# A change to a kernel

A Trainium2 kernel in raw Bass. Each change is traced through the code before it is run; then its result is given, and at the end why.

## The inputs

From the reference program:

~~~python
kernel_name = 'mk_vit_tower_d1_tok_img768_r4_a41bc5'
~~~

The reference program's inputs, by name, type and shape:

~~~text
x: float32 [16, 3, 96, 96]
L0_tok_conv_w: float32 [192, 3, 16, 16]
L0_tok_conv_b: float32 [192]
L0_tok_pos_table: float32 [1024, 192]
L0_attn_w_in: float32 [576, 192]
L0_attn_w_out: float32 [192, 192]
L0_ffn_Wg: float32 [128, 192]
L0_ffn_e_bias: float32 [128]
L0_ffn_W_gate_up: float32 [128, 192, 928]
L0_ffn_W_down: float32 [128, 464, 192]
L0_ffn_Wsg: float32 [192, 928]
L0_ffn_Wsu: float32 [192, 928]
L0_ffn_Wsd: float32 [928, 192]
~~~

## The kernel

This version passes the check below. Parts that the changes do not touch are left out, as marked.

~~~python
from contextlib import ExitStack
import numpy as np
import concourse.bass as bass
from concourse import mybir
F32 = mybir.dt.float32
BF16 = mybir.dt.bfloat16
I32 = mybir.dt.int32
U32 = mybir.dt.uint32
ALU = mybir.AluOpType
ACT = mybir.ActivationFunctionType
AX = mybir.AxisListType
RMAX = bass.bass_isa.ReduceOp.max
IMAGES, CHANNELS, SIDE, PATCH = 16, 3, 96, 16
GRID = SIDE // PATCH
SEQ = GRID * GRID
TOKENS = IMAGES * SEQ
PIXELS = CHANNELS * PATCH * PATCH
PIX_CHUNKS = PIXELS // 128
D = 192
HALF = D // 2
TABLE_SIDE = 32
BUSY_LOAD, BUSY_NORM, BUSY_BATCH, BUSY_NORM2, BUSY_ITEMS = 6, 16, 10, 18, 3
TT = 96
NT = TOKENS // TT
HEADS, HD = 12, 16
HEADS_HALF = HEADS // 2
PAIRS = IMAGES // 2
DVE_PAIRS, POOL_PAIRS = 2, 3
BN_BY_DVE = 3
SLOT = 64
ROW = HEADS * SEQ
REP = 3
GROUPS = HEADS // REP
E, TOPK, CAP, INNER = 128, 6, 192, 464
WIDE = 2 * INNER
DOWN_FULL = 3
DOWN_REST = INNER - DOWN_FULL * 128
KEPT_MAX = TOKENS * TOPK
XROWS = KEPT_MAX + TT
XCOLS = D + 2
ITEMS_MAX = E + KEPT_MAX // (TT + 1)
PASSES_MAX = ITEMS_MAX // 2 + 1
STEPS, LAG = 2 * NT, 2
RANKS_STEP, TABLES_STEP = 2, 4
POOL_STEPS, POOL_AMID, DVE_FROM_TILE = 6, 2, 3
TABLE = ITEMS_MAX + 7
RING = 4
NOWHERE = 65536.0
TAKEN = -1e30
ROUTE_SCALE = 2.5
MAGIC = 12582912.0
QMAX = 127.0
TINY = 1e-8
EPS = 1e-5
C_IDENT = 0
C_BEFORE = 128
C_ONES = 256
C_POS = 384
C_COUNT = C_POS + TOKENS
C_HEADK = C_COUNT + TABLE
C_HEADV = C_HEADK + HEADS_HALF * SEQ
C_INDEX = C_HEADV + REP * SEQ
C_END = C_INDEX + 3
def constants():
    c = np.zeros((128, C_END), np.float32)
    c[:, C_IDENT:C_IDENT + 128] = np.eye(128)
    c[:, C_BEFORE:C_BEFORE + 128] = np.triu(np.ones((128, 128)), 1)
    c[:, C_ONES:C_ONES + 128] = 1
    for t in range(TOKENS):
        down, across = t % SEQ // GRID, t % GRID
        quarter = 2 * (down // (GRID // 2)) + across // (GRID // 2)
        c[SEQ // 4 * quarter + down % (GRID // 2) * (GRID // 2) + across % (GRID // 2), C_POS + t] = 1
    c[SEQ, C_POS:C_POS + TOKENS] = 1
    c[:, C_COUNT:C_COUNT + TABLE] = np.arange(TABLE)
    for p in range(HALF):
        h = p // HD
        c[p, C_HEADK + h * SEQ:C_HEADK + (h + 1) * SEQ] = 1
        c[p, C_HEADV + h % REP * SEQ:C_HEADV + (h % REP + 1) * SEQ] = 1
    c[:, C_INDEX] = np.arange(128)
    c[:, C_INDEX + 2] = np.arange(128) + TOKENS
    return c
def table_steps():
    edges = np.arange(1.0 / TABLE_SIDE, 1.0, 1.0 / TABLE_SIDE, dtype=np.float32)
    at = np.arange(0.0, 1.0 - 1e-6, 1.0 / GRID, dtype=np.float32)
    return [int(v) for v in np.searchsorted(edges, at, side="right")]
def vit_tower(nc, patches, conv_w, conv_b, pos_table, w_in, w_out, w_gate, e_bias,
              w_gate_up, w_down, ws_gate, ws_up, ws_down, consts, out):
    steps = table_steps()
    x_rows = nc.dram_tensor("x_rows", [XROWS, XCOLS], F32).ap()
    sums = [nc.dram_tensor(name, [TOKENS + TT, D], F32).ap() for name in ("sums_even", "sums_odd")]
    with ExitStack() as ctx:
        def sem(name):
            return ctx.enter_context(nc.semaphore(name))
        def keep(name, shape, dt=F32):
            return ctx.enter_context(nc.sbuf_tensor(name, shape, dt))
        cst = keep("cst", [128, C_END])
        ident = cst[:, C_IDENT:C_IDENT + 128]
        before = cst[:, C_BEFORE:C_BEFORE + 128]
        ones = cst[:, C_ONES:C_ONES + 128]
        count = cst[:, C_COUNT:C_COUNT + TABLE]
        ident_b = keep("ident_b", [128, 128], BF16)
        before_b = keep("before_b", [128, 128], BF16)
        ones_b = keep("ones_b", [128, 128], BF16)
        h = keep("h", [TT, NT, D])
        wg = keep("wg", [HALF, 2, E])
        bias = keep("bias", [TT, E])
        sh_gu = keep("sh_gu", [HALF, 2, 2, WIDE])
        sh_d = keep("sh_d", [128, 2, DOWN_FULL + 1, D])
        stat = keep("stat", [TT, NT, 6])
        mv = keep("mv", [TT, NT, 2])
        nrm = keep("nrm", [TT, 4, NT])
        zrow = keep("zrow", [TT, XCOLS])
        am = keep("am", [128, 12])
        gm = keep("gm", [128, 12])
        sc = keep("sc", [128, 40])
        magic = keep("magic", [128, 1])
        minus_magic = keep("minus_magic", [128, 1])
        spare = keep("spare", [1, 1])
        idle = keep("idle", [128, 512], BF16)
        ps = ctx.enter_context(nc.psum_tensor("ps", [128, 8, 512], F32))
        def bank_b(i, n):
            return ps[:, i, 0:n // 2].bitcast(BF16)
        with ExitStack() as part:
            def attn(name, shape, dt=F32):
                return part.enter_context(nc.sbuf_tensor(name, shape, dt))
            xp = attn("xp", [128, NT, PIX_CHUNKS, TT])
            cw = attn("cw", [128, PIX_CHUNKS, D])
            pos = attn("pos", [SEQ + 1, D])
            z = attn("z", [TT, NT, D])
            zT = attn("zT", [HALF, 2, TOKENS])
            wi = attn("wi", [HALF, 2, 3 * D])
            wi_q = attn("wi_q", [HALF, 2, 3 * D])
            wo = attn("wo", [HALF, 2, D])
            wo_q = attn("wo_q", [HALF, 2, D], BF16)
            qkv = attn("qkv", [HALF, 6, TOKENS])
            qk = qkv[:, 0:4, :]
            v_q = attn("v_q", [HALF, 2, TOKENS], BF16)
            v_rep = attn("v_rep", [HALF, 2, IMAGES, REP * SEQ], BF16)
            q_q = attn("q_q", [HALF, 2, IMAGES, SLOT], BF16)
            k_q = attn("k_q", [HALF, 2, TOKENS], BF16)
            k_blk = attn("k_blk", [HALF, 2, IMAGES, HEADS_HALF * SEQ], BF16)
            sums_in = attn("sums_in", [TT, 2, NT, D])
            v_blk = attn("v_blk", [REP * SEQ, IMAGES, D], BF16)
            s = attn("s", [128, PAIRS, ROW])
            row = attn("row", [128, 4, PAIRS * HEADS])
            a_q = attn("a_q", [128, PAIRS, ROW], BF16)
            aT = attn("aT", [REP * SEQ, PAIRS, GROUPS, 2, SLOT], BF16)
            headk_b = attn("headk_b", [HALF, HEADS_HALF * SEQ], BF16)
            headv_b = attn("headv_b", [HALF, REP * SEQ], BF16)
            c_t = attn("c_t", [128, PAIRS, D])
            c_q = attn("c_q", [128, PAIRS, D], BF16)
            cT = attn("cT", [HALF, 2, TOKENS], BF16)
            zq = qk[:, 0:2, :].rearrange("p a (b c) -> p (a b) c", c=D)
            y_t = qk[:, 2:4, :].rearrange("p a (b c) -> p (a b) c", c=D)
            r = sums_in[:, 0, :, :]
            cen = sums_in[:, 1, :, :]
            sq = s[0:TT, 0:3, 0:2 * D].rearrange("p a (b c) -> p a b c", b=2)
            bn = s[0:TT, 4, 0:2 * D].rearrange("p (a c) -> p a c", a=2)
            bn2 = s[0:TT, 5, 0:2 * D].rearrange("p (a c) -> p a c", a=2)
            peak = s[0:TT, 6, 0:2 * D].rearrange("p (a c) -> p a c", a=2)
        def moe(name, shape, dt=F32):
            return ctx.enter_context(nc.sbuf_tensor(name, shape, dt))
        z2 = moe("z2", [TT, NT, D])
        z2T = moe("z2T", [HALF, 2, TOKENS])
        sig = moe("sig", [TT, NT, E])
        choice = moe("choice", [TT, NT, E])
        top = moe("top", [TT, NT, 8])
        topi = moe("topi", [TT, NT, 8], U32)
        topf = moe("topf", [TT, NT, 8])
        mask = moe("mask", [TT, NT, E], BF16)
        place = moe("place", [TT, NT, E])
        base_row = moe("base_row", [TT, E])
        late = moe("late", [TT, NT, E])
        pick = moe("pick", [TT, 2, TOPK, E])
        weight = moe("weight", [TT, NT, TOPK])
        dest = moe("dest", [TT, NT, TOPK])
        dest_i = moe("dest_i", [TT, NT, TOPK], I32)
        wsum = moe("wsum", [TT, 3, NT])
        pairs = moe("pairs", [TT, NT, TOPK, XCOLS])
        ecol = moe("ecol", [128, 16])
        ecol_b = moe("ecol_b", [128, 4], BF16)
        kept_b = moe("kept_b", [128, TT], BF16)
        lim_col = moe("lim_col", [128, 2, TT])
        oh = moe("oh", [128, 4, TABLE])
        tab = moe("tab", [1, 6, TABLE], I32)
        past = moe("past", [1, TABLE])
        limit = moe("limit", [TT, TABLE + 1])
        r_gu = moe("r_gu", [HALF, RING, 2 * WIDE])
        r_d = moe("r_d", [128, RING, (DOWN_FULL + 1) * D])
        xt = moe("xt", [TT, 2, XCOLS])
        xT = moe("xT", [HALF, 2, TT])
        silu_g = moe("silu_g", [TT, INNER])
# ... lines 193 to 206 left out
        def col(i, p=128):
            return sc[0:p, i:i + 1]
# ... lines 209 to 230 left out
        r_ready, mean_done, cen_ready, sq_ready, sq_done = sem("r_ready"), sem("mean_done"), sem("cen_ready"), sem("sq_ready"), sem("sq_done")
# ... lines 232 to 241 left out
        def both(name):
            return [sem(name + "_even"), sem(name + "_odd")]
# ... lines 244 to 253 left out
        dve_chain = sem("dve_chain")
        def half_rows(dram, a):
            rows = TOKENS // 2
            return dram[a * rows:(a + 1) * rows, :].rearrange("(t p) d -> p t d", p=TT)
        def half_tiles(a):
            return slice(a * NT // 2, (a + 1) * NT // 2)
        def shared_turned(n):
            return (4, innerT) if n == STEPS - 1 else (2, sh_iT)
        def product_ready(n):
            return (sh_in_ready[0], n + 1) if n < POOL_STEPS else (sh_in_ready[1], n - POOL_STEPS + 1)
# ... lines 264 to 267 left out
        def load_positions(engine, a):
            run = step * (quarter_side - 1) + 1
            table = pos_table.rearrange("(a r b c) d -> a b r c d", a=2, r=half_side, b=2)
            for b in range(2):
                first = quarter_side ** 2 * (2 * a + b)
                engine.dma_start(pos[first:first + quarter_side ** 2, :], table[a, b, 0:run:step, 0:run:step, :]).then_inc(ld_pos[a], 16)
        @block.sync
        def _(sp):
            sp.dma_start(cw[:], conv_w).then_inc(ld_conv, 16)
            for t in range(NT):
                sp.dma_start(xp[:, t, :, :], patches[:, t, :, :]).then_inc(ld_pix[t], 16)
            sp.dma_start(wi[:], w_in).then_inc(ld_wi, 16)
            sp.dma_start(wo[:], w_out).then_inc(ld_wo, 16)
            sp.dma_start(cst[:, 0:C_POS], consts[:, 0:C_POS]).then_inc(ld_const, 16)
            sp.dma_start(cst[:, C_COUNT:C_END], consts[:, C_COUNT:C_END]).then_inc(ld_const, 16)
            for i in range(2):
                part = slice(i * INNER, (i + 1) * INNER)
                sp.dma_start(sh_gu[:, i, :, 0:INNER], ws_gate[:, part].rearrange("(c p) n -> p c n", p=HALF)).then_inc(ld_shared, 16)
                sp.dma_start(sh_gu[:, i, :, INNER:WIDE], ws_up[:, part].rearrange("(c p) n -> p c n", p=HALF)).then_inc(ld_shared, 16)
                full = ws_down[i * INNER:i * INNER + DOWN_FULL * 128, :]
                sp.dma_start(sh_d[:, i, 0:DOWN_FULL, :], full.rearrange("(c p) n -> p c n", p=128)).then_inc(ld_shared, 16)
                sp.dma_start(sh_d[0:DOWN_REST, i, DOWN_FULL, :], ws_down[i * INNER + DOWN_FULL * 128:(i + 1) * INNER, :]).then_inc(ld_shared, 16)
            sp.wait_ge(tables_ready, 1)
            sp.wait_ge(rows_zeroed, 16)
            expert_pairs = sp.value_load(tab[0:1, 4, 1:2], min_val=1, max_val=E // 2)
            def load_expert(order, j):
                expert = sp.value_load(tab[0:1, 2, bass.ds(order, 1)], min_val=0, max_val=E - 1)
                free_at = sp.value_load(tab[0:1, 3, bass.ds(order, 1)], min_val=1, max_val=ITEMS_MAX + 2)
                sp.wait_ge(yy_done, free_at)
                sp.nop()
                slot = (order + 1) % RING
                sp.dma_start(r_gu[:, bass.ds(slot, 1), :].rearrange("p a (c n) -> p (a c) n", c=2),
                             w_gate_up[bass.ds(expert, 1)].rearrange("a (c p) n -> p (a c) n", p=HALF)).then_inc(gu_loaded[j], 16)
                sp.dma_start(r_d[:, bass.ds(slot, 1), 0:DOWN_FULL * D].rearrange("p a (c n) -> p (a c) n", n=D),
                             w_down[bass.ds(expert, 1), 0:DOWN_FULL * 128, :].rearrange("a (c p) n -> p (a c) n", p=128)).then_inc(d_loaded[j], 16)
                sp.dma_start(r_d[0:DOWN_REST, bass.ds(slot, 1), DOWN_FULL * D:(DOWN_FULL + 1) * D].rearrange("p a n -> p (a n)"),
                             w_down[bass.ds(expert, 1), DOWN_FULL * 128:INNER, :].rearrange("a p n -> p (a n)")).then_inc(rest_loaded[j], 16)
            def expert_landed(j, loads):
                for part in (d_loaded, rest_loaded, gu_loaded):
                    sp.wait_ge(part[j], 16 * loads)
                sp.sem_inc(weights_ready, 1)
            load_expert(0, 0)
            with sp.Fori(0, expert_pairs) as i:
                load_expert(2 * i + 1, 1)
                expert_landed(0, i + 1)
                load_expert(2 * i + 2, 0)
                expert_landed(1, i + 1)
            expert_landed(0, expert_pairs + 1)
            passes = sp.value_load(tab[0:1, 4, 2:3], min_val=1, max_val=PASSES_MAX)
            evens = sp.value_load(tab[0:1, 4, 3:4], min_val=1, max_val=ITEMS_MAX // 2 + 1)
            for j in range(2):
                sp.wait_ge(y_added[j], 16 * (evens, passes)[j] + 16)
                sp.nop()
                for a in range(2):
                    sp.dma_start(last[:, j, half_tiles(a), :], half_rows(sums[j], a)).then_inc(last_loaded[a][j], 16)
            sp.wait_ge(last_added, 1)
            sp.dma_start(half_rows(out, 0), last[:, 0, half_tiles(0), :]).then_inc(stored[0], 16)
            sp.wait_ge(x_loaded[1], 16 * passes + 16)
            sp.wait_ge(y_added[0], 16 * passes + 16)
            sp.sem_inc(all_landed, 1)
            for a in range(2):
                sp.wait_ge(stored[a], 16)
# ... lines 330 to 340 left out
            def all_max(first, width=1):
                n[0] += 1
                pool.wait_ge(amax, n[0])
                pool.partition_all_reduce(gm[:, first:first + width], am[:, first:first + width], 128, RMAX).then_inc(gmax, 1)
# ... lines 345 to 371 left out
            def shared_product(n):
                pool.wait_ge(sh_silu, n + 1)
                pool.wait_ge(sh_u_ready, n + 1)
                if n >= LAG:
                    pool.wait_ge(sh_T_done, n - LAG + 1)
                pool.tensor_tensor(sh_i[:, n % LAG, :], sh_g[:, n % LAG, :], sh_u[:, n % LAG, :], ALU.mult).then_inc(sh_in_ready[0], 1)
            for n in range(POOL_STEPS - POOL_AMID):
                shared_product(n)
            pool.wait_ge(rows_zeroed, 16)
            pool.wait_ge(zcopy_ready, TOPK)
            for i in range(NT):
                pool.wait_ge(pairs_ready, i + 1)
                for k in range(TOPK):
                    pool.indirect_dma_start(x_rows[:, :], bass.IndirectOffsetOnAxis(dest_i[:, i, k:k + 1], 0),
                                            pairs[:, i, k, :], None, bounds_check=XROWS - 1, oob_is_err=False).then_inc(scattered, 16)
                    if i < POOL_AMID and k == 2:
                        shared_product(POOL_STEPS - POOL_AMID + i)
            pool.wait_ge(tables_ready, 1)
            pool.wait_ge(sums_stored, 16)
            passes = pool.value_load(tab[0:1, 4, 2:3], min_val=1, max_val=PASSES_MAX)
            last_row = pool.to_reg(TOKENS + TT - 1)
            with pool.Fori(0, passes) as i:
                now = pool.snap(i + 1)
                soon = pool.snap(i + 2)
                for j in range(2):
                    q = 1 - j
                    pool.wait_ge(y_added[q], 16 * now)
                    pool.wait_ge(y_ready[q], (now, soon)[j])
                    pool.sem_inc(y_taken, 1)
                    pool.indirect_dma_start(sums[q][:, :], bass.IndirectOffsetOnAxis(goal[:, q:q + 1], 0), yrow[:, q, :], None,
                                            bounds_check=last_row, compute_op=ALU.add).then_inc(y_added[q], 16)
        @block.scalar
        def _(act):
            act.dma_start(cst[0:SEQ + 1, C_POS:C_COUNT], consts[0:SEQ + 1, C_POS:C_COUNT]).then_inc(ld_pos[0], 16)
            load_positions(act, 0)
            act.dma_start(wg[:], w_gate).then_inc(ld_wg, 16)
            act.dma_start(bias[:], e_bias.partition_broadcast(TT)).then_inc(ld_wg, 16)
            act.wait_ge(zeroed, 6)
            act.wait_ge(scaled, 1)
            act.activation(wi_q[:], wi[:], ACT.Identity, bias=magic[0:HALF, :], scale=col(WI_I, HALF)).then_inc(wi_shift, 1)
            act.wait_ge(scaled, 2)
            act.activation(wo[:], wo[:], ACT.Identity, bias=magic[0:HALF, :], scale=col(WO_I, HALF)).then_inc(wo_shift, 1)
            for i in range(3):
                act.wait_ge(conv_done, i + 1)
                act.activation(h[:, 2 * i:2 * i + 2, :], ps[0:TT, i, 0:2 * D].rearrange("p (a c) -> p a c", a=2), ACT.Copy).then_inc(h_ready, 1)
            act.wait_ge(var_ready, 1)
            act.activation(nrm[:, 1, :], nrm[:, 0, :], ACT.Sqrt).then_inc(std_ready, 1)
            for g in range(4):
                half, kc = g // 2, g % 2
                act.wait_ge(zT_done, g + 1)
                act.activation(zT[:, kc, half * 288:(half + 1) * 288], ps[0:HALF, 3 + g, 0:288], ACT.Copy).then_inc(zT_ready, 1)
            def out_of_psum(g):
                m, half = g // 2, g % 2
                act.wait_ge(proj_done, g + 1)
                act.activation(qkv[:, m, half * 288:(half + 1) * 288], ps[0:HALF, g % 8, 0:288], ACT.Copy).then_inc(proj_copied, 1)
            for g in range(8):
                out_of_psum(g)
            act.wait_ge(scaled, 4)
            for c in range(2):
                for first, inverse in ((2, K_I), (0, Q_I)):
                    act.activation(qkv[:, first + c, :], qkv[:, first + c, :], ACT.Identity, bias=magic[0:HALF, :], scale=col(inverse, HALF)).then_inc(qk_shift, 1)
                if c == 0:
                    for g in range(8, 12):
                        out_of_psum(g)
            for p in range(PAIRS):
                act.wait_ge(s_done, p + 1)
                act.activation(s[:, p, :], ps[:, p, 0:ROW], ACT.Copy).then_inc(s_copied, 1)
            act.wait_ge(v_scaled, 1)
            act.activation(qkv[:, 4:6, :], qkv[:, 4:6, :], ACT.Identity, bias=magic[0:HALF, :], scale=col(V_I, HALF)).then_inc(v_shift, 1)
            act.wait_ge(v_shift, 1)
            for kc in range(2):
                act.activation(v_q[:, kc, :], qkv[:, 4 + kc, :], ACT.Identity, bias=minus_magic[0:HALF, :]).then_inc(v_rounded, 1)
            act.activation(spare[:], zrow[0:1, 0:1], ACT.Exp)
            act.wait_ge(scaled, 5)
            for p in range(DVE_PAIRS, PAIRS):
                act.activation(s[:, p, :], s[:, p, :], ACT.Identity, bias=magic[:, :], scale=col(S_I)).then_inc(s_shift, 1)
            for p in range(PAIRS):
                act.wait_ge(s_diff, p + 1)
                act.activation(s[:, p, :], s[:, p, :], ACT.Exp, scale=col(S_S)).then_inc(e_done, 1)
            for i in range(4):
                act.wait_ge(v_turned, i + 1)
                act.activation(v_blk[:, 4 * i:4 * i + 4, :], bank_b(4 + i, 4 * D)[0:REP * SEQ, :].rearrange("p (b c) -> p b c", b=4), ACT.Copy).then_inc(vblk_ready, 1)
            for p in range(PAIRS):
                act.wait_ge(aT_done, p + 1)
                act.activation(aT[:, p, :, :, 0:SEQ],
                               bank_b(p % 4, 512)[0:REP * SEQ, :].rearrange("p (g i q) -> p g i q", g=GROUPS, i=2)[:, :, :, 0:SEQ],
                               ACT.Copy).then_inc(aT_ready, 1)
            act.wait_ge(scaled, 3)
            act.activation(zq, z[:, :, :], ACT.Identity, bias=magic[0:TT, :], scale=col(Z_I, TT)).then_inc(z_shift, 1)
            act.wait_ge(scaled, 7)
            for p in range(0, PAIRS, 2):
                act.activation(c_t[:, p:p + 2, :], ps[:, 4 + p // 2, 0:2 * D].rearrange("p (a c) -> p a c", a=2),
                               ACT.Identity, bias=magic[:, :], scale=col(C_I)).then_inc(c_shift, 1)
            for p in range(PAIRS):
                act.wait_ge(cT_done, p + 1)
                act.activation(cT[:, :, 2 * p * SEQ:2 * (p + 1) * SEQ].rearrange("p c (i q) -> p c i q", i=2),
                               bank_b(p % 4, 256)[0:HALF, :].rearrange("p (c i q) -> p c i q", c=2, i=2)[:, :, :, 0:SEQ],
                               ACT.Copy).then_inc(cT_ready, 1)
            act.wait_ge(scaled, 8)
            for i in range(3):
                act.activation(y_t[:, 2 * i:2 * i + 2, :], ps[0:TT, 4 + i, 0:2 * D].rearrange("p (a c) -> p a c", a=2),
                               ACT.Identity, bias=magic[0:TT, :], scale=col(Y_I, TT)).then_inc(y_shift, 1)
            act.activation(spare[:], zrow[0:1, 0:1], ACT.Sqrt)
            for i in range(3):
                act.wait_ge(cen_ready, i + 1)
                act.activation(sq[:, i, :, :], cen[:, 2 * i:2 * i + 2, :], ACT.Square).then_inc(sq_ready, 1)
            act.wait_ge(var_ready, 2)
            act.activation(bn[:, 1, :], bn[:, 0, :], ACT.Sqrt).then_inc(std_ready, 1)
            act.wait_ge(scaled, 9)
            later = slice(BN_BY_DVE, NT)
            act.activation(cen[:, later, :], cen[:, later, :], ACT.Identity, bias=magic[0:TT, :], scale=col(R_I, TT)).then_inc(bn_rounded, 1)
            act.wait_ge(bn_rounded, 1)
            act.activation(cen[:, later, :], cen[:, later, :], ACT.Identity, bias=minus_magic[0:TT, :]).then_inc(bn_rounded, 1)
            act.wait_ge(var_ready, 3)
            act.activation(nrm[:, 1, :], nrm[:, 0, :], ACT.Sqrt).then_inc(std_ready, 1)
            for g in range(4):
                half, kc = g // 2, g % 2
                act.wait_ge(z2T_done, g + 1)
                act.activation(z2T[:, kc, half * 288:(half + 1) * 288], ps[0:HALF, g, 0:288], ACT.Copy).then_inc(z2T_ready, 1)
            for i in range(2):
                n = 4 if i == 0 else 2
                act.wait_ge(logits_done, i + 1)
                act.activation(sig[:, 4 * i:4 * i + n, :], ps[0:TT, 4 + i, 0:n * E].rearrange("p (a c) -> p a c", a=n), ACT.Sigmoid).then_inc(sig_ready, 1)
            for n in range(STEPS + LAG):
                m = n - LAG
                if n == STEPS - 1:
                    act.wait_ge(tables_ready, 1)
                    passes = act.value_load(tab[0:1, 4, 2:3], min_val=1, max_val=PASSES_MAX)
                    second_row = act.value_load(tab[0:1, 1, 1:2], min_val=0, max_val=KEPT_MAX)
                if n < STEPS:
                    act.wait_ge(sh_gu_done, 2 * n + 1)
                    if m >= 0:
                        act.wait_ge(*product_ready(m))
                    act.activation(sh_g[:, n % LAG, :], ps[0:TT, 0, 0:INNER], ACT.Silu).then_inc(sh_silu, 1)
                if m >= 0:
                    act.wait_ge(sh_T_done, m + 1)
                    bank, rows_T = shared_turned(m)
                    if 1 <= m < STEPS - 1:
                        act.wait_ge(sh_y_done, m)
                    act.activation(rows_T[:, 0:DOWN_FULL, :], ps[:, bank, 0:DOWN_FULL * TT].rearrange("p (a c) -> p a c", c=TT), ACT.Copy).then_inc(sh_T_ready, 1)
                    act.activation(rows_T[0:DOWN_REST, DOWN_FULL, :], ps[0:DOWN_REST, bank, DOWN_FULL * TT:(DOWN_FULL + 1) * TT], ACT.Copy).then_inc(sh_T_ready, 1)
                if n < STEPS:
                    act.wait_ge(sh_gu_done, 2 * n + 2)
                    act.activation(sh_u[:, n % LAG, :], ps[0:TT, 1, 0:INNER], ACT.Copy).then_inc(sh_u_ready, 1)
                if n < TOPK // 2:
                    for k in (2 * n, 2 * n + 1):
                        act.activation(pairs[:, :, k, 0:D], z2[:, :, :], ACT.Copy).then_inc(zcopy_ready, 1)
                if n == STEPS + LAG - 1:
                    act.wait_ge(scattered, 16 * NT * TOPK)
                    act.dma_start(xt[:, 0, :], x_rows[0:TT, :]).then_inc(first_x, 16)
                if m >= 0 and m % 2:
                    act.wait_ge(sh_y_done, m + 1)
                    act.activation(sh_y[:, m // 2, :], ps[0:TT, 3, 0:D], ACT.Copy).then_inc(sh_y_ready, 1)
            act.dma_start(xt[:, 1, :], x_rows[bass.ds(second_row, TT), :]).then_inc(x_loaded[1], 16)
            act.wait_ge(first_xT, 1)
            act.activation(xT[:, :, :], ps[0:HALF, 4, 0:2 * TT].rearrange("p (a c) -> p a c", a=2), ACT.Copy).then_inc(xT_ready[0], 1)
            act.sem_inc(silu_ready[1], 1)
            act.wait_ge(sums_ready, 1)
            act.dma_start(sums[0][0:TOKENS, :].rearrange("(t p) d -> p t d", p=TT), sh_y[:, :, :]).then_inc(sums_stored, 16)
            with act.Fori(0, passes) as i:
                now = act.snap(i + 1)
                for j in range(2):
                    next_row = act.value_load(tab[0:1, 1, bass.ds(2 * i + (j + 2), 1)], min_val=0, max_val=KEPT_MAX)
                    act.wait_ge(g_done[j], now)
                    act.wait_ge(inner_ready[1 - j], now)
                    act.activation(silu_g[:], ps[0:TT, 0, 0:INNER], ACT.Silu).then_inc(silu_ready[j], 1)
                    act.wait_ge(noted[j], now)
                    act.nop()
                    act.dma_start(xt[:, j, :], x_rows[bass.ds(next_row, TT), :]).then_inc(x_loaded[j], 16)
                    act.wait_ge(xT_done[1 - j], now)
                    act.activation(xT[:, :, :], ps[0:HALF, 4, 0:2 * TT].rearrange("p (a c) -> p a c", a=2), ACT.Copy).then_inc(xT_ready[1 - j], 1)
            act.wait_ge(last_added, 2)
            act.dma_start(half_rows(out, 1), last[:, 0, half_tiles(1), :]).then_inc(stored[1], 16)
        @block.tensor
        def _(pe):
            def keep_busy(times):
                for _ in range(times):
                    pe.matmul(ps[:, 7, :], idle[:, 0:128], idle[:, :], start=True, stop=True)
            pe.wait_ge(idle_ready, 1)
            keep_busy(BUSY_LOAD)
            pe.sem_inc(yy_done, 1)
            pe.wait_ge(ld_conv, 16)
            for t in range(NT):
                pe.wait_ge(ld_pix[t], 16)
                dst = ps[0:TT, t // 2, (t % 2) * D:(t % 2 + 1) * D]
                for c in range(PIX_CHUNKS):
                    pe.matmul(dst, xp[:, t, c, :], cw[:, c, :], start=(c == 0), stop=False)
                if t == 0:
                    pe.wait_ge(ld_pos[0], 16 * 3)
                    pe.wait_ge(ld_pos[1], 16 * 3)
                mm = pe.matmul(dst, cst[0:SEQ + 1, C_POS + t * TT:C_POS + (t + 1) * TT], pos[:, :], start=False, stop=True)
                if t % 2:
                    mm.then_inc(conv_done, 1)
            def turned(src, first_bank, ready, done):
                for g in range(4):
                    half, kc = g // 2, g % 2
                    pe.wait_ge(ready, 3 * half + 3)
                    for j in range(3):
                        mm = pe.transpose(ps[0:HALF, first_bank + g, j * TT:(j + 1) * TT],
                                          src[:, 3 * half + j, kc * HALF:(kc + 1) * HALF], ident[0:TT, 0:TT])
                    mm.then_inc(done, 1)
            pe.wait_ge(ld_const, 32)
            keep_busy(BUSY_NORM)
            turned(z, 3, z_ready, zT_done)
            pe.wait_ge(wi_ready, 1)
            pe.wait_ge(zT_ready, 4)
            for g in range(12):
                m, half = g // 2, g % 2
                if g >= 8:
                    pe.wait_ge(proj_copied, g - 7)
                for kc in range(2):
                    mm = pe.matmul(ps[0:HALF, g % 8, 0:288], wi_q[:, kc, m * HALF:(m + 1) * HALF],
                                   zT[:, kc, half * 288:(half + 1) * 288], start=(kc == 0), stop=(kc == 1))
                mm.then_inc(proj_done, 1)
            pe.wait_ge(proj_copied, 12)
            for c in range(2):
                pe.wait_ge(q_ready, c + 1)
                pe.wait_ge(kblk_ready, c + 1)
                for p in range(PAIRS):
                    for b in range(2):
                        mm = pe.matmul(ps[b * SLOT:(b + 1) * SLOT, p, c * 216:(c + 1) * 216],
                                       q_q[:, c, 2 * p + b, :], k_blk[:, c, 2 * p + b, :], start=True, stop=True)
                    if c == 1:
                        mm.then_inc(s_done, 1)
            pe.wait_ge(s_copied, PAIRS)
            pe.wait_ge(consts_b, 4)
            for img in range(IMAGES):
                for kc in range(2):
                    pe.wait_ge(vrep_ready, 2)
                    at = img % 4 * D + kc * HALF
                    mm = pe.transpose(bank_b(4 + img // 4, 4 * D)[0:REP * SEQ, at:at + HALF], v_rep[:, kc, img, :], ident_b[0:HALF, 0:HALF])
                if img % 4 == 3:
                    mm.then_inc(v_turned, 1)
            pe.wait_ge(vblk_ready, 4)
            for p in range(PAIRS + 1):
                if p < PAIRS:
                    pe.wait_ge(a_ready, p + 1)
                    if p >= 4:
                        pe.wait_ge(aT_ready, p - 3)
                    for g in range(GROUPS):
                        mm = pe.transpose(bank_b(p % 4, 512)[0:REP * SEQ, g * 128:(g + 1) * 128],
                                          a_q[:, p, g * REP * SEQ:(g + 1) * REP * SEQ], ident_b[:, :])
                    mm.then_inc(aT_done, 1)
                if p >= 1:
                    q = p - 1
                    pe.wait_ge(aT_ready, q + 1)
                    for b in range(2):
                        for g in range(GROUPS):
                            at = (q % 2) * D + g * REP * HD
                            mm = pe.matmul(ps[b * SLOT:(b + 1) * SLOT, 4 + q // 2, at:at + REP * HD],
                                           aT[:, q, g, b, :], v_blk[:, 2 * q + b, g * REP * HD:(g + 1) * REP * HD],
                                           start=True, stop=True)
                    mm.then_inc(c_done, 1)
            pe.wait_ge(aT_ready, PAIRS)
            for p in range(PAIRS):
                pe.wait_ge(c_ready, p // 2 + 1)
                if p >= 4:
                    pe.wait_ge(cT_ready, p - 3)
                for kc in range(2):
                    mm = pe.transpose(bank_b(p % 4, 256)[0:HALF, kc * 128:(kc + 1) * 128],
                                      c_q[:, p, kc * HALF:(kc + 1) * HALF], ident_b[:, :])
                mm.then_inc(cT_done, 1)
            pe.wait_ge(cT_ready, PAIRS)
            pe.wait_ge(wo_ready, 1)
            for t in range(NT):
                for kc in range(2):
                    mm = pe.matmul(ps[0:TT, 4 + t // 2, (t % 2) * D:(t % 2 + 1) * D], cT[:, kc, t * TT:(t + 1) * TT],
                                   wo_q[:, kc, :], start=(kc == 0), stop=(kc == 1))
                if t % 2:
                    mm.then_inc(y_done, 1)
            keep_busy(BUSY_BATCH)
            for t in range(NT):
                pe.wait_ge(r_ready, t // 2 + 1)
                mm = pe.matmul(ps[0:TT, 7, 0:D], ones[0:TT, 0:TT], r[:, t, :], start=(t == 0), stop=(t == NT - 1))
            mm.then_inc(mean_done, 1)
            for t in range(NT):
                pe.wait_ge(sq_ready, t // 2 + 1)
                mm = pe.matmul(ps[0:TT, 6, 0:D], ones[0:TT, 0:TT], sq[:, t // 2, t % 2, :], start=(t == 0), stop=(t == NT - 1))
            mm.then_inc(sq_done, 1)
            pe.wait_ge(scaled, 9)
            keep_busy(BUSY_NORM2)
            turned(z2, 0, z2_ready, z2T_done)
            pe.wait_ge(z2T_ready, 4)
            pe.wait_ge(ld_wg, 32)
            for t in range(NT):
                for kc in range(2):
                    mm = pe.matmul(ps[0:TT, 4 + t // 4, (t % 4) * E:(t % 4 + 1) * E], z2T[:, kc, t * TT:(t + 1) * TT],
                                   wg[:, kc, :], start=(kc == 0), stop=(kc == 1))
                if t in (3, NT - 1):
                    mm.then_inc(logits_done, 1)
            def shared_gate_up(n, up):
                t, half = n // 2, n % 2
                if n >= 1:
                    pe.wait_ge((sh_silu, sh_u_ready)[up], n)
                for kc in range(2):
                    mm = pe.matmul(ps[0:TT, up, 0:INNER], z2T[:, kc, t * TT:(t + 1) * TT],
                                   sh_gu[:, half, kc, up * INNER:(up + 1) * INNER], start=(kc == 0), stop=(kc == 1))
                mm.then_inc(sh_gu_done, 1)
            def shared_turn(n):
                pe.wait_ge(*product_ready(n))
                bank = shared_turned(n)[0]
                for c in range(DOWN_FULL + 1):
                    rows = 128 if c < DOWN_FULL else DOWN_REST
                    mm = pe.transpose(ps[0:rows, bank, c * TT:(c + 1) * TT], sh_i[:, n % LAG, c * 128:c * 128 + rows], ident[0:TT, 0:TT])
                mm.then_inc(sh_T_done, 1)
            def shared_down(n):
                t, half = n // 2, n % 2
                pe.wait_ge(sh_T_ready, 2 * n + 2)
                if half == 0 and t >= 1:
                    pe.wait_ge(sh_y_ready, t)
                for c in range(DOWN_FULL + 1):
                    rows = 128 if c < DOWN_FULL else DOWN_REST
                    mm = pe.matmul(ps[0:TT, 3, 0:D], shared_turned(n)[1][0:rows, c, :], sh_d[0:rows, half, c, :],
                                   start=(half == 0 and c == 0), stop=(half == 1 and c == DOWN_FULL))
                mm.then_inc(sh_y_done, 1)
            def ranks():
                for t in range(NT):
                    pe.wait_ge(mask_ready, t + 1)
                    for j in range(t):
                        pe.matmul(ps[0:TT, 6 + t // 4, (t % 4) * E:(t % 4 + 1) * E], ones_b[0:TT, 0:TT], mask[:, j, :], start=(j == 0), stop=False)
                    pe.matmul(ps[0:TT, 6 + t // 4, (t % 4) * E:(t % 4 + 1) * E], before_b[0:TT, 0:TT], mask[:, t, :], start=(t == 0), stop=True)
                pe.wait_ge(sig_ready, 2)
                for t in range(NT):
                    mm = pe.matmul(ps[:, 5, 0:1], mask[:, t, :], ones_b[0:TT, 0:1], start=(t == 0), stop=(t == NT - 1))
                mm.then_inc(rank_done, 1)
            def bases():
                pe.wait_ge(kept_ready, 1)
                pe.matmul(ps[0:TT, 5, 128:256], kept_b[:, :], before_b[:, :], start=True, stop=True)
                pe.matmul(ps[:, 5, 256:260], before_b[:, :], ecol_b[:, :], start=True, stop=True).then_inc(base_done, 1)
            def tables():
                pe.wait_ge(hot_ready, 1)
                for dst, value in ((ps[0:1, 4, 0:TABLE], 0), (ps[0:1, 5, 0:TABLE], 1)):
                    for second in range(2):
                        pe.matmul(dst, ecol[:, 8 + 4 * second + value:9 + 4 * second + value], oh[:, second, :],
                                  start=(second == 0), stop=(second == 1))
                pe.matmul(ps[0:1, 5, 256:256 + TABLE], ecol[:, 10:11], oh[:, 2, :], start=True, stop=True)
                pe.matmul(ps[0:1, 4, 256:256 + TABLE], ecol[:, 11:12], oh[:, 3, :], start=True, stop=True)
                pe.matmul(ps[0:1, 6, 0:2], ones[:, 0:1], ecol[:, 4:6], start=True, stop=True)
                pe.matmul(ps[0:TT, 7, 0:TABLE], lim_col[:, 0, :], oh[:, 0, :], start=True, stop=False)
                pe.matmul(ps[0:TT, 7, 0:TABLE], lim_col[:, 1, :], oh[:, 1, :], start=False, stop=True).then_inc(table_done, 1)
            pe.wait_ge(ld_shared, 16 * 8)
            for n in range(STEPS + LAG):
                if n < STEPS:
                    shared_gate_up(n, 0)
                if n == RANKS_STEP + 1:
                    bases()
                if LAG <= n < STEPS + LAG - 1:
                    shared_turn(n - LAG)
                if n < STEPS:
                    shared_gate_up(n, 1)
                if n == STEPS + LAG - 2:
                    pe.wait_ge(tables_ready, 1)
                    shared_turn(STEPS - 1)
                if n >= LAG:
                    shared_down(n - LAG)
                if n == RANKS_STEP:
                    ranks()
                if n == TABLES_STEP:
                    tables()
            def turn_x(j, done):
                for kc in range(2):
                    mm = pe.transpose(ps[0:HALF, 4, kc * TT:(kc + 1) * TT], xt[:, j, kc * HALF:(kc + 1) * HALF], ident[0:TT, 0:TT])
                mm.then_inc(done, 1)
            pe.wait_ge(tables_ready, 1)
            passes = pe.value_load(tab[0:1, 4, 2:3], min_val=1, max_val=PASSES_MAX)
            pe.wait_ge(first_x, 16)
            turn_x(0, first_xT)
            pe.wait_ge(sh_T_ready, 2 * STEPS)
            pe.wait_ge(sh_y_ready, NT)
            pe.wait_ge(bank_zeroed, 1)
            keep_busy(BUSY_ITEMS)
            with pe.Fori(0, passes) as i:
                now = pe.snap(i + 1)
                x_now = pe.snap(16 * now)
                order = [None, None]
                for j in range(2):
                    q = 1 - j
                    order[j] = pe.value_load(tab[0:1, 0, bass.ds(2 * i + j, 1)], min_val=0, max_val=E)
                    gu = r_gu[:, bass.ds(order[j] % RING, 1), :].rearrange("p a n -> p (a n)")
                    pe.wait_ge(weights_ready, order[j])
                    pe.wait_ge(xT_ready[j], now)
                    pe.wait_ge(silu_ready[q], now)
                    for kc in range(2):
                        mm = pe.matmul(ps[0:TT, 0, 0:INNER], xT[:, kc, :], gu[:, kc * WIDE:kc * WIDE + INNER], start=(kc == 0), stop=(kc == 1))
                    mm.then_inc(g_done[j], 1)
                    pe.wait_ge(inner_ready[q], now)
                    for c in range(DOWN_FULL):
                        pe.transpose(ps[:, 2, c * TT:(c + 1) * TT], inner[:, c * 128:(c + 1) * 128], ident[0:TT, 0:TT])
                    pe.transpose(ps[0:DOWN_REST, 2, DOWN_FULL * TT:(DOWN_FULL + 1) * TT], inner[:, DOWN_FULL * 128:INNER],
                                 ident[0:TT, 0:TT]).then_inc(iT_done[q], 1)
                    for kc in range(2):
                        mm = pe.matmul(ps[0:TT, 1, 0:INNER], xT[:, kc, :], gu[:, kc * WIDE + INNER:(kc + 1) * WIDE], start=(kc == 0), stop=(kc == 1))
                    mm.then_inc(u_done[j], 1)
                    pe.wait_ge(x_loaded[q], x_now)
                    turn_x(q, xT_done[q])
                    if j == 0:
                        down = pe.value_load(tab[0:1, 5, bass.ds(2 * i, 1)], min_val=0, max_val=E)
                    else:
                        down = order[0]
                    wd = r_d[:, bass.ds(down % RING, 1), :].rearrange("p a n -> p (a n)")
                    pe.wait_ge(iT_ready[q], now)
                    pe.wait_ge(y_ready[j], now)
                    for c in range(DOWN_FULL + 1):
                        rows = 128 if c < DOWN_FULL else DOWN_REST
                        mm = pe.matmul(ps[0:TT, 3, 0:D], innerT[0:rows, c, :], wd[0:rows, c * D:(c + 1) * D],
                                       start=(c == 0), stop=(c == DOWN_FULL))
                    mm.then_inc(yy_done, 1)
        @block.vector
        def _(dve):
            chain = [0]
            def link(ins):
                chain[0] += 1
                ins.then_inc(dve_chain, 1)
                dve.wait_ge(dve_chain, chain[0])
            scales = [0]
            def scale(first, unit, size, inverse, n):
                scales[0] += 1
                dve.wait_ge(gmax, n)
                if unit is None:
                    link(dve.tensor_scalar(col(T0), gm[:, first:first + 1], TINY, None, ALU.max))
                else:
                    link(dve.tensor_scalar(col(T0), gm[:, first:first + 1], col(unit), TINY, ALU.mult, ALU.max))
                link(dve.tensor_scalar(col(size), col(T0), 1.0 / QMAX, None, ALU.mult))
                link(dve.reciprocal(col(inverse), col(size)))
                if unit is not None:
                    link(dve.tensor_tensor(col(inverse), col(inverse), col(unit), ALU.mult))
            def root(var, std, t1, t2, n):
                dve.wait_ge(std_ready, n)
                link(dve.reciprocal(t1, std))
                link(dve.scalar_tensor_tensor(t2, t1, -0.5, var, ALU.mult, ALU.mult))
                link(dve.tensor_tensor(t2, t2, t1, ALU.mult))
                link(dve.scalar_tensor_tensor(t2, t2, 1.5, t1, ALU.add, ALU.mult))
            dve.memset(idle[:], 0.0).then_inc(idle_ready, 1)
            dve.wait_ge(zeroed, 6)
            dve.wait_ge(ld_wi, 16)
            dve.tensor_reduce(am[0:HALF, 0:1], wi[:], AX.XY, ALU.max, apply_absolute_value=True).then_inc(amax, 1)
            dve.wait_ge(ld_wo, 16)
            dve.tensor_reduce(am[0:HALF, 1:2], wo[:], AX.XY, ALU.max, apply_absolute_value=True).then_inc(amax, 1)
            scale(0, None, WI_S, WI_I, 1)
            dve.sem_inc(scaled, 1)
            scale(1, None, WO_S, WO_I, 2)
            dve.sem_inc(scaled, 1)
            dve.wait_ge(wi_shift, 1)
            dve.tensor_scalar(wi_q[:], wi_q[:], MAGIC, None, ALU.subtract).then_inc(wi_ready, 1)
            dve.wait_ge(wo_shift, 1)
            dve.tensor_scalar(wo_q[:], wo[:], MAGIC, None, ALU.subtract).then_inc(wo_ready, 1)
# ... lines 818 to 837 left out
            dve.wait_ge(z_ready, NT)
            dve.tensor_reduce(am[0:TT, 2:3], z[:], AX.XY, ALU.max, apply_absolute_value=True).then_inc(amax, 1)
            scale(2, None, Z_S, Z_I, 3)
            dve.sem_inc(scaled, 1)
            def largest(g):
                dve.wait_ge(proj_copied, g + 1)
                dve.tensor_reduce(row[0:HALF, 3, g:g + 1], qkv[:, g // 2, (g % 2) * 288:(g % 2 + 1) * 288], AX.X, ALU.max, apply_absolute_value=True).then_inc(proj_max, 1)
            for g in range(8):
                largest(g)
# ... lines 847 to 869 left out
            for p in range(PAIRS):
# ... lines 871 to 873 left out
                dve.wait_ge(s_copied, p + 1)
                dve.tensor_reduce(row[:, 1, p:p + 1], s[:, p, :], AX.X, ALU.max, apply_absolute_value=True).then_inc(s_max, 1)
            dve.wait_ge(s_max, PAIRS)
            dve.tensor_reduce(am[:, 6:7], row[:, 1, 0:PAIRS], AX.X, ALU.max).then_inc(amax, 1)
            def row_max(p):
                return dve.tensor_reduce(row[:, 0, p * HEADS:(p + 1) * HEADS], s[:, p, :].rearrange("p (h k) -> p h k", h=HEADS), AX.X, ALU.max)
# ... lines 880 to 920 left out
            for p in range(0, PAIRS, 2):
                dve.wait_ge(c_done, p + 2)
                ins = dve.tensor_reduce(row[:, 0, p // 2:p // 2 + 1], ps[:, 4 + p // 2, 0:2 * D], AX.X, ALU.max, apply_absolute_value=True)
            link(ins)
            dve.tensor_reduce(am[:, 8:9], row[:, 0, 0:4], AX.X, ALU.max).then_inc(amax, 1)
# ... lines 926 to 933 left out
            for i in range(3):
                dve.wait_ge(y_done, i + 1)
                ins = dve.tensor_reduce(row[0:TT, 1, i:i + 1], ps[0:TT, 4 + i, 0:2 * D], AX.X, ALU.max, apply_absolute_value=True)
            link(ins)
            dve.tensor_reduce(am[0:TT, 9:10], row[0:TT, 1, 0:3], AX.X, ALU.max).then_inc(amax, 1)
# ... lines 939 to 952 left out
            dve.wait_ge(cen_ready, 3)
            link(dve.tensor_reduce(peak[:, 0, :], cen.rearrange("p t d -> p d t"), AX.X, ALU.max, apply_absolute_value=True))
            dve.wait_ge(sq_done, 1)
            dve.tensor_scalar(bn[:, 0, :], ps[0:TT, 6, 0:D], 1.0 / TOKENS, EPS, ALU.mult, ALU.add).then_inc(var_ready, 1)
# ... lines 957 to 969 left out
            def shared_product(n):
                dve.wait_ge(sh_silu, n + 1)
                dve.wait_ge(sh_u_ready, n + 1)
                dve.wait_ge(sh_T_done, n - LAG + 1)
                dve.tensor_tensor(sh_i[:, n % LAG, :], sh_g[:, n % LAG, :], sh_u[:, n % LAG, :], ALU.mult).then_inc(sh_in_ready[1], 1)
# ... lines 975 to 998 left out
            def chosen(slot, values, into):
                for k in range(TOPK):
                    ins = dve.scalar_tensor_tensor(pick[:, slot, k, :], count[0:TT, 0:E], topf[:, t, k:k + 1], values[:, t, :],
                                                   ALU.is_equal, ALU.mult, accum_out=into[:, t, k:k + 1])
                return ins
# ... lines 1004 to 1125 left out
_NAMES = ["patches", "conv_w", "conv_b", "pos_table", "w_in", "w_out", "w_gate", "e_bias",
          "w_gate_up", "w_down", "ws_gate", "ws_up", "ws_down", "consts"]
def kernel(x, L0_tok_conv_w, L0_tok_conv_b, L0_tok_pos_table, L0_attn_w_in, L0_attn_w_out, L0_ffn_Wg,
# ... lines 1129 to 1131 left out
    def halves(w):
        return np.ascontiguousarray(np.asarray(w).T.reshape(2, HALF, -1).transpose(1, 0, 2))
# ... lines 1134 to 1145 left out
    for name, a in zip(_NAMES, values):
        arrays[f"in_{name}"] = np.ascontiguousarray(a)
        args.append(nc.dram_tensor(f"in_{name}", a.shape, mybir.dt.from_np(a.dtype), kind="ExternalInput").ap())
    out = nc.dram_tensor("out_h", (IMAGES, SEQ, D), F32, kind="ExternalOutput").ap()
# ... lines 1150 to 1153 left out
~~~

## The check

Each version is built for the chip and then run in the instruction-level simulator with its race detector on. The run must end, and the outputs must be finite and agree with the reference within bounds. A version can fail by a data race, a semaphore race, a deadlock, NaN or inf, wrong values, a read of memory that it has not written, or a refusal by the build. The simulator fills memory that was never written with NaN and refuses most reads of bytes that still belong to an earlier tile.

## Change 1, to the kernel above

~~~diff
--- before.py
+++ after.py
@@ -19,7 +19,7 @@
 D = 192
 HALF = D // 2
 TABLE_SIDE = 32
-BUSY_LOAD, BUSY_NORM, BUSY_BATCH, BUSY_NORM2, BUSY_ITEMS = 6, 16, 10, 18, 3
+BUSY_LOAD, BUSY_NORM, BUSY_BATCH, BUSY_MEAN, BUSY_NORM2, BUSY_ITEMS = 6, 16, 10, 4, 16, 3
 TT = 96
 NT = TOKENS // TT
 HEADS, HD = 12, 16
@@ -644,6 +644,7 @@
                 pe.wait_ge(r_ready, t // 2 + 1)
                 mm = pe.matmul(ps[0:TT, 7, 0:D], ones[0:TT, 0:TT], r[:, t, :], start=(t == 0), stop=(t == NT - 1))
             mm.then_inc(mean_done, 1)
+            keep_busy(BUSY_MEAN)
             for t in range(NT):
                 pe.wait_ge(sq_ready, t // 2 + 1)
                 mm = pe.matmul(ps[0:TT, 6, 0:D], ones[0:TT, 0:TT], sq[:, t // 2, t % 2, :], start=(t == 0), stop=(t == NT - 1))
~~~

### Trace

1. Hunk by hunk.
   - Hunk 1: the constants tuple gains `BUSY_MEAN = 4`, and `BUSY_NORM2` goes from 18 to 16. Six names stand against the six values 6, 16, 10, 4, 16, 3.
   - Hunk 2: on the tensor queue, `keep_busy(BUSY_MEAN)` is added between `mm.then_inc(mean_done, 1)` and the loop that sums squares. It touches `ps[:, 7, :]` and `idle`. No semaphore is added or removed.

2. Constants. `keep_busy(BUSY_NORM2)` now issues 16 dummy matmuls instead of 18. They stand behind `pe.wait_ge(scaled, 9)` and increment nothing, so no count changes. The unpacking has equal lengths, and `BUSY_MEAN` is defined before use. This part closes.

3. Operands of the new instructions. Each one is `pe.matmul(ps[:, 7, :], idle[:, 0:128], idle[:, :], start=True, stop=True)`. The contraction is 128, the output has 128 partitions and 512 fp32 columns, which is exactly one 2 KiB bank, and both inputs are bf16. `idle` is filled by `dve.memset(idle[:], 0.0).then_inc(idle_ready, 1)`, and the tensor queue passed `pe.wait_ge(idle_ready, 1)` at its start. Shapes, legality and initialised inputs all close.

4. What bank 7 holds at that point. The loop before it runs t = 0..5:
   - t = 0 waits `r_ready >= 1` and writes `ps[0:TT, 7, 0:D]` with start=True.
   - t = 3 waits `r_ready >= 2` and accumulates.
   - t = 5 waits `r_ready >= 3`, accumulates with stop=True, and carries the increment of `mean_done` to 1.
   
   Partitions 0..95, columns 0..191 of bank 7 then hold the column sums of `r`. The product is over `ones[0:TT, 0:TT]`, so this is the batch sum that the centring needs.

5. Question: do the four new matmuls destroy a live value? Each covers partitions 0..127 and columns 0..511 of bank 7, so it contains the whole mean region. `idle` is zero, so the region is overwritten with 0.0. The value is dead only if its reader has finished. The event that lets a reader begin is `mean_done` reaching 1, raised as the last mean matmul completes. The next tensor instruction is the first dummy matmul. No `pe.wait_ge` stands between them; inside `keep_busy` there is only the matmul.

6. Who reads the mean. The instruction that consumes `mean_done` lies in the left-out vector lines 939 to 952. It is not guessed at in detail, but the bounds are visible. The sum exists only in PSUM bank 7, since `mm` wrote nothing else. The Trainium skill's PSUM page says GpSimd and DMA cannot reach PSUM and TensorE only writes it, so VectorE or ScalarE must read it. The printed scalar code has no wait on `mean_done` and no read of bank 7 here; it goes from `act.activation(spare[:], zrow[0:1, 0:1], ACT.Sqrt)` to `act.wait_ge(cen_ready, i + 1)`. That leaves the vector engine as reader.

7. Could an earlier wait order that read before the dummies? The last tensor waits before them are `r_ready` at 3, and these come before the mean is complete, so they cannot cover a read of it. In the version before the change, the next tensor work was the squares loop, which writes `ps[0:TT, 6, 0:D]` in bank 6 after `pe.wait_ge(sq_ready, 1)`. `sq_ready` follows `cen_ready`, and `cen` is r minus the mean, so that chain lies downstream of the read. The next use of bank 7 after it was `keep_busy(BUSY_NORM2)`, behind `scaled >= 9`, also downstream. The new call stands in front of both chains, so neither orders it.

8. Timing, to see whether the pair meets. The reader can leave its wait only once `mean_done` is 1, while the first dummy is already queued behind the last mean matmul. A 512-column fp32-output write then runs concurrently with a vector read of the same bank and quadrants 0..2. The skill's PSUM page makes exactly that pair a bank collision, and also lets the read see replaced data. Unordered write against read holds on every schedule.

9. Remaining places. The squares loop still starts bank 6 with start=True at t = 0, and the dummies clear written-bits only in bank 7, whose group has stopped. `BUSY_BATCH` precedes the mean loop on the same queue, and the mean's own start=True overwrites its zeros. No deadlock arises, since the dummies wait on nothing.

10. Weighing. One fault was found: the four added matmuls overwrite bank 7 while the vector read of the mean is released at the same moment, with no edge between them. Zeros in place of the mean would be the numeric effect, but the unordered access is met first. The forecast is a data race on PSUM bank 7 between TensorE and the reader of the mean.

Verdict before the run: it fails with a data race (chance of passing: 3 in 100).

### Result

The version failed with a data race.

~~~text
PsumBankConflict: PSUM bank conflict (core 0): DVE READ(ps) and the earlier PE WRITE(ps) both use PSUM bank 7, partitions 0-31, and nothing orders them: the earlier instruction is PE instruction #308 and engine DVE is only synchronized with PE instructions through #304.
Prior Instruction I-1355 :  PE Matmult out=[dt.float32@ps_set+3584:[[4096, 128], [1, 512]]] in=[dt.bfloat16@idle_set:[[512, 128], [1, 512]], dt.bfloat16@idle_set:[[512, 128], [1, 128]]] start_tensor_calc=True stop_tensor_calc=True tile_size=(128, 128) tile_position=(0, 0) 
Current Instruction I-2197 : DVE TensorScalarPtr wait:S[mean_done]>=1 out=[dt.float32@s_set+1728:[[3456, 96], [1, 192]]] in=[dt.float32@ps_set+3584:[[4096, 96], [1, 192]], 0.001736111111111111] op0=AluOpType.mult reverse0=False op1=AluOpType.bypass reverse1=False apply_transpose=False is_tensor_scalar_addr=False is_scalar_tensor_tensor=False is_tensor_tensor_scan=False negate_second_output=False  update:S[dve_chain]++1
~~~

## Trying a fix

Steps 5 to 8 found this. The message's PE #308 is the fourth dummy; DVE, released by `mean_done`, is synchronized only through #304, the last mean matmul. Offset 3584 is bank 7. The dummies need a bank without pending readers; waiting for the mean's reader would reduce the intended filling.

~~~diff
--- before.py
+++ after.py
@@ -545,7 +545,7 @@
         @block.tensor
         def _(pe):
-            def keep_busy(times):
+            def keep_busy(times, bank=7):
                 for _ in range(times):
-                    pe.matmul(ps[:, 7, :], idle[:, 0:128], idle[:, :], start=True, stop=True)
+                    pe.matmul(ps[:, bank, :], idle[:, 0:128], idle[:, :], start=True, stop=True)
             pe.wait_ge(idle_ready, 1)
             keep_busy(BUSY_LOAD)
@@ -645,5 +645,5 @@
                 mm = pe.matmul(ps[0:TT, 7, 0:D], ones[0:TT, 0:TT], r[:, t, :], start=(t == 0), stop=(t == NT - 1))
             mm.then_inc(mean_done, 1)
-            keep_busy(BUSY_MEAN)
+            keep_busy(BUSY_MEAN, 3)
             for t in range(NT):
                 pe.wait_ge(sq_ready, t // 2 + 1)
~~~

Bank 3 last held the transposes of pairs 3 and 7; `pe.wait_ge(cT_ready, PAIRS)` orders ScalarE's copies before the dummies. Its next printed use is `turned(z2, 0, z2_ready, z2T_done)`, later on the tensor queue and starting afresh. Bank 7 keeps the mean, and the other calls keep their default. No count or allocation changes. The remaining risk is an access to bank 3 in a left-out vector line, which is unlikely. Chance of passing: 95 in 100.

The patched version passed the check.

The run confirms that bank 3 is free for the four dummies and shows no further fault; the patched version was not run on a chip. The patch cures the fault: it adds no wait and gives up no part of the change. That no left-out vector line touches bank 3 at that point was a guess, which the pass bears out. `BUSY_NORM2` at 16 was not tested alone.

## Why change 1 failed

The rule comes from the message and the Trainium skill's PSUM page: nothing may leave two engines unordered on one bank and quadrant. In the original kernel the next bank 7 dummies stood behind `pe.wait_ge(scaled, 9)`.

A chip would meet the fault too. If the accesses overlap, the page gives a collision with status 1004 and mostly wrong data; a late read finds zeros, since `idle` is zero (not run).

The trace in hindsight. The forecast of the trace was right. Step 5 decided it, by seeing that no wait stands between the increment of `mean_done` and the first dummy; step 7 ruled out later chains.

Step 6 inferred a reader that stands in left-out vector lines, and the message confirms it. Step 8 took it as given that the two accesses overlap in time; the message shows only that nothing orders them. Step 7's claim that the earlier chains lie downstream of that read also leaned on those lines, and the message does not show it in full. Step 9 named no second fault, and the patched version passes with the same squares loop in bank 6.

To carry over. When filler matmuls are added, check that they overwrite no value that is still to be read, and that every access by another engine to the chosen PSUM bank in the quadrants they write, earlier or later, is ordered against them, directly or through a chain of waits.
